# A change to a kernel

A Trainium2 kernel in raw Bass. Each change is traced through the code before it is run; then its result is given, and at the end why.

## The inputs

The reference program's inputs, by name, type and shape:

~~~text
x: float32 [2, 512, 1024]
ctx_4096: float32 [2, 1024, 1024]
L0_attn_attn_qkvw: float32 [1024, 3072]
L0_attn_attn_qkvb: float32 [3072]
L0_attn_attn_ow: float32 [1024, 1024]
L0_attn_attn_ob: float32 [1024]
L0_xattn_x1_scale: float32 [1]
L0_xattn_x1_zp: float32 [1]
L0_xattn_x2_scale: float32 [1]
L0_xattn_x2_zp: float32 [1]
L0_ffn_W_base: float32 [1024, 1024]
L0_ffn_b_base: float32 [1024]
L0_ffn_W_router: float32 [8, 1024]
L0_ffn_A: float32 [8, 16, 1024]
L0_ffn_B: float32 [8, 1024, 16]
~~~

## The kernel

This version passes the check below. Parts that the changes do not touch are left out, as marked.

~~~python
import concourse.bass as bass
from concourse import mybir
from concourse.alu_op_type import AluOpType as ALU
from contextlib import ExitStack
def decoder_layer(nc, xT, x, wqkv, qkvb, ow, ob, ctx_in, scales, wbT, bb, art, bt, out):
    f32, f32r, bf16, u32 = mybir.dt.float32, mybir.dt.float32r, mybir.dt.bfloat16, mybir.dt.uint32
    ACT = mybir.ActivationFunctionType
    AX = mybir.AxisListType.X
    P = 128
    H = x.shape[1]
    TOK = x.shape[0]
    NB = ctx_in.shape[0]
    S = TOK // NB
    KT = H // P
    HD = 32
    HPG = P // HD
    G = H // P
    QT = S // P
    NS = HPG * QT
    UNITS = G * NB
    SM_SCALE = float(HD) ** -0.5
    NE = 8
    ER = art.shape[2] - NE
# ... lines 24 to 29 left out
    NT = TOK // P
    PACK_INC = 6 * 16
    FIRST = KT - 1
    es = ExitStack()
    with es:
        KB = 1024
# ... lines 36 to 44 stand in the diff
        q_hi = at("q_hi", 100, [P, S], f32r)
        q_lo = at("q_lo", 102, [P, S], f32r)
        k_hi = at("k_hi", 104, [P, S], f32r)
        k_lo = at("k_lo", 106, [P, S], f32r)
        qp = at("qp", 108, [P, 2, HPG, S], f32r)
        kp = at("kp", 124, [P, 2, HPG, S], f32r)
        probs = at("probs", 140, [P, HPG, QT, S], f32)
        v_nat = at("v_nat", 172, [P, 2, QT, P], f32)
        vT = at("vT", 176, [P, S], f32)
# ... lines 54 to 56 left out
        r_all = at("r_all", 186, [P, S], f32)
        ctxs = at("ctxs", 188, [P, S], f32)
# ... lines 59 to 62 left out
        c_raw = at("c_raw", 192, [P, H], f32)
        ob_sb = at("ob_sb", 200, [P, H], f32)
        c_q = at("c_q", 204, [P, H], bf16)
# ... lines 66 to 75 left out
        c2 = at("c2", 64, [P, NB, KT, H], bf16)
        c1T = at("c1T", 96, [P, 2, KT, P], bf16)
        cx_raw = [at(f"cx_raw{q}", off, [P, KT, P], f32) for q, off in enumerate((88, 92, 100, 104))]
        homes = [(192, 196), (80, 84), (108, 112), (116, 120)]
        cx_hi = [at(f"cx_hi{q}", a, [P, KT, P], f32r) for q, (a, _) in enumerate(homes)]
        cx_lo = [at(f"cx_lo{q}", b, [P, KT, P], f32r) for q, (_, b) in enumerate(homes)]
        quant = at("quant", 140, [P, H], f32)
# ... lines 83 to 103 stand in the diff
        banks = [es.enter_context(nc.psum_tensor(f"bank{i}", [P, 512], f32)) for i in range(8)]
        PROJ0, PROJ1, ST0, CTX = 0, 1, 4, 6
        MAX = (2, 3, 7)
        def rows_bank(s):
            return CTX if isinstance(s, int) and s == UNITS else PROJ0
# ... lines 109 to 115 left out
        ctx_d = nc.dram_tensor("ctx_scratch", [H, TOK], f32).ap()
        c2_d = nc.dram_tensor("c2_scratch", [NB * KT, P, H], bf16).ap()
        x2_d = nc.dram_tensor("x2_scratch", [TOK, H], f32).ap()
        r_d = nc.dram_tensor("r_scratch", [NS, P], f32).ap()
        r_heads = r_d.rearrange("(j t) q -> j (t q)", t=QT)
        ow_v = ow.rearrange("(k p) n -> p k n", p=P)
        wb_v = wbT.rearrange("(k p) n -> p k n", p=P)
        ctx_v = ctx_d.rearrange("(k p) t -> p k t", p=P)
        ctx_tiles = ctx_in.rearrange("b (k p) n -> (b k) p n", p=P)
        names = """x_hi_ok x_lo_ok wq_hi wq_lo bias_in const_in w_in w_hi_ok w_split proj_done hi_ok lo_ok vT_ok vt_mm v_ok
        max_mm rowmax m_mm m_hi_ok m_ok shift_in st_mm exp_ok sum_ok pv_mm r_ok r_mm r_row_ok r_out r_in ctx_ok
        ctx_out const_ok idb_ok ctxq_in ctxq_1 ctxq_2 ctxq_ok c2_out ow_hi ow_lo wb_in const_w
        cs_mm corr_ok sc_ok
        cx_pool cx_hi_ok cx_lo_ok cx_split cx7_hi cx7_lo xr_ok a_half a_mm r1_half r1_ok st1 mv1 ve1 rstd1 nm1 x1_ok qp1 qp2 c1_ok tr_mm c1T_ok
        b_mm k1 kc_ok x1c_ok t_ok r2_ok st2 mv2 ve2 rstd2 nm2 x2_ok
        bt_in bt_hi_ok bt_ok art_in wb_hi wb_lo_even wb_lo_odd xt_mm xt_ok xthi_ok xtlo_ok h_mm rv1 rv2 rv3 re_ok
        rw1 weights comb_ok hw_ok hwt_mm hwthi_ok hwtlo_ok c_mm c_half xb_ok r3_ok st3 mv3 ve3 rstd3 nm3
        wv_hi o_ok o_first o_second r3_half passed plus_ok scale_q w_scaled""".split()
        sem = {n: es.enter_context(nc.semaphore(n)) for n in names}
        big_in = [[es.enter_context(nc.semaphore(f"big_in{b}_{k}")) for k in range(KT)] for b in range(NB)]
        c2_in = [es.enter_context(nc.semaphore(f"c2_in{b}")) for b in range(NB)]
# ... lines 137 to 165 left out
        def wait_alone(eng, semaphore, value):
            eng.wait_ge(semaphore, value)
            eng.sem_inc(sem["passed"], 1)
        def bank(i, lo=0, hi=512):
            return banks[i][:, lo:hi]
# ... lines 171 to 177 stand in the diff
                load_x(0, k)
                if k == 0:
                    sp.dma_start(bias[:, :, :], qkvb).then_inc(sem["bias_in"], 16)
            sp.dma_start(w_raw[:, 2], wqkv[0, :, 2]).then_inc(wv_in, 16)
            for k in range(KT):
# ... lines 183 to 185 left out
            def pack(s, par, j, which):
                rows = slice(j * HD, (j + 1) * HD)
# ... lines 188 to 190 left out
                    parts = ((kp, 0, k_hi), (kp, PACK_HI2, k_hi), (kp, PACK_LO, k_lo))
                if not isinstance(s, int) or s >= 2:
                    sp.wait_ge(sem["st_mm"], NS * (s - 2) + QT * (j + 1))
                for dst, row, src in parts:
                    sp.dma_start(dst[row:row + HD, par, j, :].bitcast(f32), src[rows, :].bitcast(f32)).then_inc(packed[j], 16)
# ... lines 196 to 202 stand in the diff
            def load_tile(n):
                q, ks = n % 2, KT - 1 if n < NT // 2 else KT
                if 4 <= n < 6:
                    sp.wait_ge(sem["cx_lo_ok"], n - 1)
                elif n >= 6:
                    sp.wait_ge(sem["cx_split"], n - 5)
                sp.dma_start(cx_raw[raw_home(n)][:, 0:ks], ctx_v[:, 0:ks, n * P:(n + 1) * P]).then_inc(by_parity["a_in"][q], 16)
            def store_context(u, q, gu):
                wait_alone(sp, sem["ctx_ok"], u + 1)
                sp.dma_start(ctx_d[bass.ds(gu * P, P), q * S:(q + 1) * S], ctxs[:, :]).then_inc(sem["ctx_out"], 16)
# ... lines 213 to 217 left out
            def spread_recip(u):
# ... lines 219 to 221 left out
                for j in range(HPG):
                    sp.dma_start(r_all[j * HD:(j + 1) * HD, :], r_heads[j:j + 1, :].to_broadcast([HD, S])).then_inc(sem["r_in"], 16)
# ... lines 224 to 228 left out
            def step(s, par, g):
# ... lines 230 to 281 left out
                if isinstance(s, int) and s == 1:
                    sp.dma_start(ob_sb[:, :], ob.rearrange("(a n) -> a n", a=1).to_broadcast([P, H])).then_inc(sem["const_w"], 16)
# ... lines 284 to 327 left out
            sp.wait_ge(sem["ctx_out"], 16 * (UNITS - 1))
            load_tile(4)
            sp.wait_ge(sem["a_mm"], 2)
            load_c2(1)
# ... lines 332 to 338 stand in the diff
            load_tile(7)
            store_x2(1)
            load_x2(0, 0)
            load_residual(6)
            store_x2(2)
            load_x2(1, 1)
            load_residual(7)
# ... lines 346 to 358 stand in the diff
            load_x2(3, 1)
            store(0, 0)
            store_x2(7)
            store(1, 1)
            for q in range(2):
                sp.wait_ge(by_parity["x2_out"][q], 16 * NT // 2)
            with sp.Fori(2, NT // 2) as i:
# ... lines 366 to 369 left out
            store(NT - 2, 0)
            for half, done in ((1, "o_second"), (0, "o_first")):
                cols = slice(half * 512, (half + 1) * 512)
                sp.wait_ge(sem[done], 1)
                sp.dma_start(out[(NB * S - P):NB * S, cols], r3[:, 1, cols]).then_inc(by_parity["o_out"][1], 16)
            for q in range(2):
                sp.wait_ge(by_parity["o_out"][q], 16 * NT // 2 + 16 * q)
        @block.tensor
        def _(pe):
            def split_mm(dst, lhs, rhs, k, last_k, first=None):
                for n, (a, b) in enumerate(((0, 0), (0, 1), (1, 0))):
# ... lines 381 to 384 left out
            def out_group(n, h, k):
                if k == 0 and h == 0:
                    if n < NT // 2:
                        pe.wait_ge(sem["cx_lo_ok"], n + 1)
                    else:
                        pe.wait_ge(sem["cx_split"], n + 1 - NT // 2)
# ... lines 391 to 398 left out
                    if n == 6:
                        pe.wait_ge(sem["corr_ok"], NB)
# ... lines 401 to 404 left out
                        pe.wait_ge(sem["exp_ok"], NS * UNITS)
                if n == 0:
                    pe.wait_ge(sem["ow_lo"], h * KT + k + 1)
                if k == KT - 1 and n < NT // 2:
# ... lines 409 to 422 stand in the diff
                    if not isinstance(s, int) or s >= 2:
                        pe.wait_ge(sem["m_ok"], s - 1)
                    if isinstance(s, int) and s == 1:
                        pe.wait_ge(sem["const_ok"], 1)
# ... lines 427 to 429 left out
                def project(n):
                    piece, k = n // KT, n % KT
                    dst = bank(ST0 if (first or second) and piece == 2 else PROJ1 if piece != 1 else PROJ0)
                    if first:
                        if piece == 0:
                            pe.wait_ge(sem["x_lo_ok"], k + 1)
# ... lines 436 to 447 left out
                        if piece == 1:
                            pe.wait_ge(sem["v_ok"], s)
                        if piece == 2:
                            pe.wait_ge(sem["lo_ok"], 2 * s + 1)
# ... lines 452 to 458 stand in the diff
                    j, t = n // QT, n % QT
                    if t == 0:
                        pe.wait_ge(packed[j], PACK_INC * s)
                    if n >= 2 and isinstance(s, int) and s == UNITS:
# ... lines 463 to 591 left out
            def context_product(m):
# ... lines 593 to 597 left out
                if m == NT - 1:
                    pe.wait_ge(sem["xt_ok"], 2)
                for h in range(2):
                    for k in range(KT):
                        mm = nc.tensor.matmul(bank(product_banks[h]), c1T[:, m % 2, k, :], c2[:, m // (NT // 2), k, h * 512:(h + 1) * 512],
                                              start=(k == 0), stop=(k == KT - 1))
                mm.then_inc(sem["b_mm"], 1)
            def transpose_x2(n, par, i):
                pe.wait_ge(by_parity["x2_in"][par], 16 * (i + 1))
                if isinstance(n, int) and n == 0:
                    pe.wait_ge(sem["r1_ok"], NT - 1)
                    into = first_x2_banks
                else:
                    pe.wait_ge(sem["xt_ok"], n)
                    into = x2_banks
                    if isinstance(n, int) and n <= 2:
                        pe.wait_ge(sem["t_ok"], NT - 2 + n)
# ... lines 615 to 617 left out
            def hidden(n):
                pe.wait_ge(sem["xt_ok"], n + 1)
                if isinstance(n, int) and n == 0:
                    pe.wait_ge(sem["art_in"], 16)
                else:
                    pe.wait_ge(sem["hw_ok"], n)
                for k in range(KT):
                    mm = nc.tensor.matmul(banks[hidden_bank][:, 0:ER + NE], x2T[:, k, :], art_sb[:, k, :], start=(k == 0), stop=(k == KT - 1))
                mm.then_inc(sem["h_mm"], 1)
            def base(n, par, h, more=True):
                if h == 0:
# ... lines 629 to 631 left out
                    elif n == 1:
                        pe.wait_ge(sem["r1_ok"], NT)
                for k in range(KT):
                    if not more and k == 2:
                        experts(n, par, (0,))
# ... lines 637 to 643 stand in the diff
                    pe.wait_ge(sem["hwtlo_ok"], n)
                    if isinstance(n, int) and n == 1:
                        pe.wait_ge(sem["c1T_ok"], NT)
                else:
                    pe.wait_ge(sem["c1T_ok"], NT - 1)
                nc.tensor.transpose(banks[hw_bank][:, 0:P], hw[:, :], ident[:, :]).then_inc(sem["hwt_mm"], 1)
            def experts(n, par, halves=(0, 1)):
                pe.wait_ge(sem["hwtlo_ok"], n + 1)
                if isinstance(n, int) and n == 0:
                    pe.wait_ge(sem["bt_ok"], 1)
                for h in halves:
                    cols = slice(h * 512, (h + 1) * 512)
                    mm = split_mm(bank(base_banks[par][h]), (hwT_hi[:, :], hwT_lo[:, :]), (bt_hi[:, cols], bt_lo[:, cols]), 0, 0, first=False)
                mm.then_inc(sem["c_mm" if h else "c_half"], 1)
            def last_step(n, par, i, more):
# ... lines 659 to 665 left out
                if isinstance(n, int) and n == 0:
                    pe.wait_ge(sem["hwtlo_ok"], 1)
                    transpose_c1(NT - 1)
                experts(n, par, (0, 1) if more else (1,))
                if isinstance(n, int) and n == 0:
                    context_product(NT - 1)
# ... lines 672 to 700 left out
            with pe.Fori(1, NT // 2 - 1) as i:
                last_step(2 * i, 0, i, True)
                last_step(2 * i + 1, 1, i, True)
            last_step(NT - 2, 0, NT // 2 - 1, True)
            last_step(NT - 1, 1, NT // 2 - 1, False)
# ... lines 706 to 715 stand in the diff
            act.wait_ge(wv_in, 16)
            nc.scalar.activation(w_hi[:, 2].rearrange("p k c -> p (k c)"), w_raw[:, 2].rearrange("p k c -> p (k c)"), ACT.Identity).then_inc(sem["wv_hi"], 1)
            def step(s, par, g):
                proj, maxima, finish = stages(s)
                prev = not isinstance(s, int) or s >= 1
# ... lines 721 to 740 left out
                def pack_first_keys(j):
                    rows = slice(j * HD, (j + 1) * HD)
# ... lines 743 to 748 left out
                if proj:
# ... lines 750 to 754 left out
                    nc.scalar.activation(vT[:, :], bank(ST0 if isinstance(s, int) and s <= 1 else PROJ1), ACT.Identity,
# ... lines 756 to 767 left out
            def split_cx(n):
                q = n % 2
                act.wait_ge(by_parity["a_in"][q], 16 * (n // 2 + 1))
                act.wait_ge(sem["a_mm"], n - 1)
                nc.scalar.activation(cx_hi[2 + q][:].rearrange("p k c -> p (k c)"), cx_raw[raw_home(n)][:].rearrange("p k c -> p (k c)"), ACT.Identity).then_inc(sem["cx_hi_ok"], 1)
            def normalise_x1(n):
                act.wait_ge(sem["nm1"], n + 1)
                nc.scalar.activation(x1s[n % 4][:, :], x1s[n % 4][:, :], ACT.Identity, scale=mv[:, 3 * (n % 2), 2:3], bias=mv[:, 3 * (n % 2), 3:4]).then_inc(sem["x1_ok"], 1)
# ... lines 776 to 781 left out
            def centre_c1(n):
# ... lines 783 to 789 left out
                nc.scalar.activation(c1[:, :], quant[:, :], ACT.Identity, bias=consts[:, 3:4], accum_out=c1_sum[:, n % 2:n % 2 + 1]).then_inc(sem["c1_ok"], 1)
            def copy_c1T(m):
                act.wait_ge(sem["tr_mm"], m + 1)
                if m >= 2:
                    act.wait_ge(sem["b_mm"], m - 1)
                nc.scalar.activation(c1T[:, m % 2].rearrange("p k c -> p (k c)"), banks[c1_bank][:, :].bitcast(bf16), ACT.Copy).then_inc(sem["c1T_ok"], 1)
            def scale_product(m):
                act.wait_ge(sem["b_mm"], m + 1)
# ... lines 798 to 800 left out
                for h in range(2):
                    last = nc.scalar.activation(qtmp[:, m % 2, h * 512:(h + 1) * 512], bank(product_banks[h]), ACT.Identity,
                                                scale=sc[:, 5:6], bias=kcol[:, 1:2])
                last.then_inc(sem["t_ok"], 1)
            def normalise_x2(m):
# ... lines 806 to 820 stand in the diff
                    act.wait_ge(sem["h_mm"], n)
                    act.wait_ge(sem["xtlo_ok"], n)
                for h in range(2):
                    mm = nc.scalar.activation(x2T[:, 4 * h:4 * h + 4, :].rearrange("p k c -> p (k c)"), bank(into[h]), ACT.Copy)
                mm.then_inc(sem["xt_ok"], 1)
            def exp_logits(n):
                act.wait_ge(sem["rv3"], n + 1)
                nc.scalar.activation(rt[:, 8:16], rt[:, 0:8], ACT.Exp, bias=rt[:, 16:17]).then_inc(sem["re_ok"], 1)
            def normalise_out(n, par):
                act.wait_ge(sem["nm3"], n + 1)
                nc.scalar.activation(r3[:, par, :], r3[:, par, :], ACT.Identity, scale=mv[:, 0, 2:3], bias=mv[:, 0, 3:4]).then_inc(sem["o_ok"], 1)
# ... lines 832 to 845 left out
            normalise_x2(0)
            scale_product(1)
            normalise_x2(1)
# ... lines 849 to 852 left out
            centre_c1(4)
            normalise_x2(2)
            split_cx(7)
            copy_c1T(4)
# ... lines 857 to 882 stand in the diff
            normalise_out(0, 0)
            scale_product(7)
            exp_logits(1)
            normalise_x2(7)
            copy_x2T(2)
            normalise_out(1, 1)
            def last_step(n, par, more):
                exp_logits(n)
# ... lines 891 to 895 left out
                nc.scalar.activation(r3[:, par, 0:512], r3[:, par, 0:512], ACT.Identity, scale=mv[:, 0, 2:3], bias=mv[:, 0, 3:4]).then_inc(sem["o_first"], 1)
            with act.Fori(1, NT // 2 - 1) as i:
                last_step(2 * i, 0, True)
                last_step(2 * i + 1, 1, True)
            last_step(NT - 2, 0, True)
            last_step(NT - 1, 1, False)
        @block.gpsimd
        def _(pool):
            def split_w(g_next, piece, done):
                pool.wait_ge(sem["w_in"], 16 * g_next)
                wait_alone(pool, sem["proj_done"], done)
                if piece == 0:
                    nc.gpsimd.tensor_scalar(w_raw[:, 0], w_raw[:, 0], SM_SCALE, 0.0, ALU.mult, ALU.add).then_inc(sem["w_scaled"], 1)
                    wait_alone(pool, sem["w_scaled"], g_next)
                nc.gpsimd.tensor_scalar(w_hi[:, piece], w_raw[:, piece], 1.0, 0.0, ALU.mult, ALU.add).then_inc(sem["w_hi_ok"], 1)
                pool.wait_ge(sem["w_hi_ok"], 3 * g_next + piece + FIRST - 1)
                nc.gpsimd.tensor_tensor(w_lo[:, piece], w_raw[:, piece], w_hi[:, piece].bitcast(f32), ALU.subtract).then_inc(sem["w_split"], 1)
            def split_first_wk(k):
                pool.wait_ge(big_in[0][k], 32)
                nc.gpsimd.tensor_scalar(w_hi[:, 1, k], w_raw[:, 1, k], 1.0, 0.0, ALU.mult, ALU.add).then_inc(sem["w_hi_ok"], 1)
                pool.wait_ge(sem["w_hi_ok"], k + 1)
                nc.gpsimd.tensor_tensor(w_lo[:, 1, k], w_raw[:, 1, k], w_hi[:, 1, k].bitcast(f32), ALU.subtract).then_inc(sem["w_split"], 1)
# ... lines 918 to 927 left out
                split_first_wk(k)
            pool.wait_ge(sem["wv_hi"], 1)
            nc.gpsimd.tensor_tensor(w_lo[:, 2], w_raw[:, 2], w_hi[:, 2].bitcast(f32), ALU.subtract).then_inc(sem["w_split"], 1)
            pool.wait_ge(sem["w_split"], FIRST + 2)
# ... lines 932 to 942 stand in the diff
                second = isinstance(s, int) and s == 1
                if second:
                    split_w(g + 1, 0, 3 * s + 1)
                if proj:
# ... lines 947 to 952 left out
                    nc.gpsimd.tensor_scalar(c_raw[:, :], c_raw[:, :], sc[:, 6:7], sc[:, 3:4], ALU.mult, ALU.add).then_inc(sem["ctxq_1"], 1)
# ... lines 954 to 958 left out
            def split_tile(n):
                home, q, ks = n if n < 2 else 2 + n % 2, n % 2, slice(0, KT - 1)
# ... lines 961 to 969 left out
                nc.gpsimd.tensor_scalar(cx_hi[home][:, ks], cx_raw[raw_home(n)][:, ks], 1.0, 0.0, ALU.mult, ALU.add).then_inc(sem["cx_pool"], 1)
                pool.wait_ge(sem["cx_pool"], n + 1)
                nc.gpsimd.tensor_tensor(cx_lo[home][:, ks], cx_raw[raw_home(n)][:, ks], cx_hi[home][:, ks].bitcast(f32), ALU.subtract).then_inc(sem["cx_lo_ok"], 1)
# ... lines 973 to 980 left out
            def residual(n):
# ... lines 982 to 984 left out
                nc.gpsimd.tensor_tensor(xres[:, n % 2, :], xres[:, n % 2, :], ob_sb[:, :], ALU.add).then_inc(sem["xr_ok"], 1)
            def rstd(ve, ok, n, row):
                pool.wait_ge(sem[ve], n)
                nc.gpsimd.tensor_tensor(mv[:, row, 2:3], mv[:, row, 1:2], consts[:, 0:1], ALU.pow).then_inc(sem[ok], 1)
            def add_correction(m):
                pool.wait_ge(sem["corr_ok"], m // (NT // 2) + 1)
# ... lines 991 to 1000 stand in the diff
                    pool.wait_ge(sem["r3_ok"], n - 1)
                elif n == 1:
                    pool.wait_ge(sem["x1c_ok"], NT)
                nc.gpsimd.tensor_tensor(xb[:, par, :], x2s[:, par, :], bb_sb[:, :], ALU.add).then_inc(sem["xb_ok"], 1)
            def rstd1(n):
                rstd("ve1", "rstd1", n + 1, 3 * (n % 2))
            def rstd2(m):
                rstd("ve2", "rstd2", m + 1, 1 + m % 2)
# ... lines 1009 to 1016 left out
            add_correction(0)
            add_correction(1)
            residual(4)
            add_correction(2)
            rstd1(3)
            residual(5)
            rstd2(0)
            add_correction(3)
            rstd2(1)
            rstd1(4)
            residual(6)
            rstd2(2)
            rstd1(5)
            residual(7)
# ... lines 1031 to 1051 stand in the diff
            rstd("ve3", "rstd3", 2, 0)
            with pool.Fori(1, NT // 2) as i:
                add_bias(2 * i, 0, i)
                rstd("ve3", "rstd3", 2 * i + 1, 0)
                add_bias(2 * i + 1, 1, i)
                rstd("ve3", "rstd3", 2 * i + 2, 0)
        @block.vector
        def _(dve):
            def split_wq(k):
                dve.wait_ge(big_in[0][k], 32)
                nc.vector.tensor_scalar(w_hi[:, 0, k], w_raw[:, 0, k], SM_SCALE, None, ALU.mult).then_inc(sem["wq_hi"], 1)
                dve.wait_ge(sem["wq_hi"], k + 1)
# ... lines 1064 to 1075 stand in the diff
                dve.wait_ge(sem["const_in"], 16 * 4)
                nc.vector.reciprocal(sc[:, 4:5], sc[:, 0:1])
                nc.vector.reciprocal(sc[:, 6:7], sc[:, 2:3])
                nc.vector.tensor_scalar(sc[:, 5:6], sc[:, 0:1], sc[:, 2:3], None, ALU.mult)
                nc.vector.tensor_scalar(sc[:, 7:8], sc[:, 1:2], 0.0, QMAX, ALU.max, ALU.min)
                nc.vector.tensor_scalar(sc[:, 8:9], sc[:, 3:4], 0.0, QMAX, ALU.max, ALU.min).then_inc(sem["sc_ok"], 1)
                dve.wait_ge(sem["sc_ok"], 1)
                nc.vector.tensor_scalar(sc[:, 7:9], sc[:, 7:9], MAGIC, -MAGIC, ALU.add, ALU.add).then_inc(sem["sc_ok"], 1)
                dve.wait_ge(sem["sc_ok"], 2)
                nc.vector.tensor_tensor(sc[:, 9:10], sc[:, 7:8], sc[:, 1:2], ALU.subtract)
                nc.vector.tensor_tensor(sc[:, 10:11], sc[:, 8:9], sc[:, 3:4], ALU.subtract).then_inc(sem["sc_ok"], 1)
                dve.wait_ge(sem["sc_ok"], 3)
                for n in range(2):
                    last = nc.vector.tensor_scalar(consts[:, 1 + n:2 + n], sc[:, 7 + n:8 + n], MAGIC, None, ALU.add)
                last.then_inc(sem["sc_ok"], 1)
                dve.wait_ge(sem["sc_ok"], 4)
            def divide(u):
# ... lines 1093 to 1098 left out
                nc.vector.tensor_tensor(ctxs[:, :], bank(context_bank(u)), r_all[:, :], ALU.mult).then_inc(sem["ctx_ok"], 1)
# ... lines 1100 to 1109 left out
            def step(s, par, g):
                proj, maxima, finish = stages(s)
                begin = isinstance(s, int) and s == 0
                def low(piece):
# ... lines 1114 to 1118 left out
                    nc.vector.tensor_scalar(hi[:, :], bank(PROJ1 if piece == 0 else PROJ0),
                                            bias[:, bass.ds(g, 1), piece:piece + 1].rearrange("p a b -> p (a b)"), None, ALU.add).then_inc(sem["hi_ok"], 1)
                    wait_alone(dve, sem["hi_ok"], 2 * s + piece + 1)
                    nc.vector.scalar_tensor_tensor(lo[:, :], bank(PROJ1 if piece == 0 else PROJ0),
                                                   bias[:, bass.ds(g, 1), piece:piece + 1].rearrange("p a b -> p (a b)"),
                                                   hi[:, :].bitcast(f32), ALU.add, ALU.subtract).then_inc(sem["lo_ok"], 1)
# ... lines 1125 to 1129 left out
                def round_context(s):
                    dve.wait_ge(sem["ctxq_2"], s + 1)
                    nc.vector.tensor_scalar(c_q[:, :], c_raw[:, :], MAGIC, consts[:, 2:3], ALU.add, ALU.subtract).then_inc(sem["ctxq_ok"], 1)
# ... lines 1133 to 1169 left out
                if maxima:
# ... lines 1171 to 1175 left out
                    nc.vector.tensor_tensor(m_row[:, 1, :], banks[rows_bank(s)][0:NS, 0:P], m_row[:, 0, :].bitcast(f32), ALU.subtract).then_inc(sem["m_ok"], 1)
# ... lines 1177 to 1189 left out
            def column_correction(b):
                dve.wait_ge(sem["cs_mm"], b + 1)
                for h in range(2):
                    last = nc.vector.tensor_scalar(corr[:, b, h * 512:(h + 1) * 512], bank(sum_banks[b][h]), sc[:, 9:10], sc[:, 5:6], ALU.mult, ALU.mult)
                last.then_inc(sem["corr_ok"], 1)
            def split_last_group(n):
                home, cols = n if n < 2 else 2 + n % 2, slice(n * P, (n + 1) * P)
                if n == 3:
                    dve.wait_ge(sem["st_mm"], NS * UNITS)
                nc.vector.tensor_copy(cx_hi[home][:, KT - 1, :], ctxs[:, cols]).then_inc(sem["cx7_hi"], 1)
                dve.wait_ge(sem["cx7_hi"], n + 1)
                nc.vector.tensor_tensor(cx_lo[home][:, KT - 1, :], ctxs[:, cols], cx_hi[home][:, KT - 1, :].bitcast(f32), ALU.subtract).then_inc(sem["cx7_lo"], 1)
# ... lines 1202 to 1208 left out
            nc.vector.tensor_scalar(sc[:, 11:12], sc[:, 9:10], sc[:, 10:11], float(H), ALU.mult, ALU.mult).then_inc(sem["sc_ok"], 1)
            nc.vector.tensor_scalar(consts[:, 3:4], consts[:, 1:2], -1.0, None, ALU.mult).then_inc(sem["sc_ok"], 1)
            def split_cx(n):
                q = n % 2
                dve.wait_ge(sem["cx_hi_ok"], n + 1 - NT // 2)
                nc.vector.tensor_tensor(cx_lo[2 + q][:, :], cx_raw[2 + q][:, :], cx_hi[2 + q][:, :].bitcast(f32), ALU.subtract).then_inc(sem["cx_split"], 1)
# ... lines 1215 to 1219 left out
            def aggregate(row, n, a, b, c):
# ... lines 1221 to 1223 left out
                nc.vector.tensor_scalar(mv[:, row, 1:2], mv[:, row, 1:2], EPS, None, ALU.add).then_inc(sem[c], 1)
            def minus_mean(row, n, ok, done):
                dve.wait_ge(sem[ok], n)
                nc.vector.tensor_scalar(mv[:, row, 3:4], mv[:, row, 0:1], mv[:, row, 2:3], -1.0, ALU.mult, ALU.mult).then_inc(sem[done], 1)
            def residual_sum(n):
# ... lines 1229 to 1233 left out
                for h in range(2):
                    cols = slice(h * 512, (h + 1) * 512)
                    dve.wait_ge(sem["a_mm" if h else "a_half"], n + 1)
                    nc.vector.tensor_tensor(x1s[n % 4][:, cols], bank(out_banks[n][h]), xres[:, n % 2, cols], ALU.add).then_inc(sem["r1_ok" if h else "r1_half"], 1)
# ... lines 1238 to 1240 left out
            def quantise(n):
                dve.wait_ge(sem["qp1"], n + 1)
                nc.vector.tensor_scalar(quant[:, :], quant[:, :], QMAX, MAGIC, ALU.min, ALU.add).then_inc(sem["qp2"], 1)
            def row_correction(m):
# ... lines 1245 to 1247 left out
                nc.vector.tensor_scalar(kcol[:, 0:1], c1_sum[:, m % 2:m % 2 + 1], sc[:, 10:11], sc[:, 11:12], ALU.mult, ALU.add).then_inc(sem["k1"], 1)
                dve.wait_ge(sem["k1"], m + 1)
                nc.vector.tensor_scalar(kcol[:, 1:2], kcol[:, 0:1], sc[:, 5:6], None, ALU.mult).then_inc(sem["kc_ok"], 1)
            def add_product(m):
                dve.wait_ge(sem["t_ok"], m + 1)
                dve.wait_ge(sem["x1c_ok"], m + 1)
                nc.vector.tensor_tensor(x1s[m % 4][:, :], x1s[m % 4][:, :], qtmp[:, m % 2, :], ALU.add).then_inc(sem["r2_ok"], 1)
            def product_stats(m):
                dve.wait_ge(sem["r2_ok"], m + 1)
                if m >= 2:
# ... lines 1258 to 1267 stand in the diff
                    dve.wait_ge(sem["c_mm"], n - 1)
                nc.vector.tensor_copy(x2T_hi[par][:].rearrange("p k c -> p (k c)"), x2T[:].rearrange("p k c -> p (k c)")).then_inc(sem["xthi_ok"], 1)
                dve.wait_ge(sem["xthi_ok"], n + 1)
                nc.vector.tensor_tensor(x2T_lo[par][:, :, :], x2T[:, :, :], x2T_hi[par][:, :, :].bitcast(f32), ALU.subtract).then_inc(sem["xtlo_ok"], 1)
            def route(n):
                logits = banks[hidden_bank][:, ER:ER + NE]
                wait_alone(dve, sem["h_mm"], n + 1)
                nc.vector.max(rt[:, 0:8], logits).then_inc(sem["rv1"], 1)
                wait_alone(dve, sem["rv1"], n + 1)
                nc.vector.max_index(ridx[:, :], rt[:, 0:8], logits).then_inc(sem["rv2"], 1)
                nc.vector.tensor_scalar(rt[:, 16:17], rt[:, 0:1], -1.0, None, ALU.mult).then_inc(sem["rv3"], 1)
                dve.wait_ge(sem["rv2"], n + 1)
                nc.vector.tensor_copy(rt[:, 21:23], ridx[:, 0:2]).then_inc(sem["rw1"], 1)
                dve.wait_ge(sem["re_ok"], n + 1)
                nc.vector.tensor_tensor(rt[:, 17:18], rt[:, 8:9], rt[:, 9:10], ALU.add).then_inc(sem["weights"], 1)
                dve.wait_ge(sem["weights"], 4 * n + 1)
                nc.vector.reciprocal(rt[:, 18:19], rt[:, 17:18]).then_inc(sem["weights"], 1)
                dve.wait_ge(sem["weights"], 4 * n + 2)
                nc.vector.tensor_scalar(rt[:, 19:21], rt[:, 8:10], rt[:, 18:19], SCALING, ALU.mult, ALU.mult).then_inc(sem["weights"], 1)
                dve.wait_ge(sem["weights"], 4 * n + 3)
                dve.wait_ge(sem["rw1"], n + 1)
                for e in range(2):
                    last = nc.vector.tensor_scalar(rt[:, 24 + 8 * e:32 + 8 * e], iota[:, :], rt[:, 21 + e:22 + e], rt[:, 19 + e:20 + e],
                                                   ALU.is_equal, ALU.mult)
                last.then_inc(sem["weights"], 1)
                dve.wait_ge(sem["weights"], 4 * n + 4)
                nc.vector.tensor_tensor(rt[:, 24:32], rt[:, 24:32], rt[:, 32:40], ALU.add).then_inc(sem["comb_ok"], 1)
                dve.wait_ge(sem["comb_ok"], n + 1)
                if not isinstance(n, int) or n >= 1:
                    dve.wait_ge(sem["hwt_mm"], n)
                nc.vector.tensor_tensor(hw[:, :].rearrange("p (e r) -> p e r", r=R), banks[hidden_bank][:, 0:ER].rearrange("p (e r) -> p e r", r=R),
                                        rt[:, 24:32].unsqueeze(2).to_broadcast([P, NE, R]), ALU.mult).then_inc(sem["hw_ok"], 1)
            def split_hw(n):
# ... lines 1301 to 1305 left out
                nc.vector.tensor_tensor(hwT_lo[:, :], banks[hw_bank][:, 0:P], hwT_hi[:, :].bitcast(f32), ALU.subtract).then_inc(sem["hwtlo_ok"], 1)
            def first_mean(n):
                minus_mean(3 * (n % 2), n + 1, "rstd1", "nm1")
            def second_mean(m):
                minus_mean(1 + m % 2, m + 1, "rstd2", "nm2")
            residual_sum(0)
            first_mean(0)
            split_last_group(3)
            dve.wait_ge(sem["cx7_lo"], NT // 2)
            divide(UNITS - 1)
            dve.wait_ge(sem["sc_ok"], 6)
            quantise(0)
            residual_sum(1)
            first_mean(1)
            row_correction(0)
            quantise(1)
            residual_sum(2)
            first_mean(2)
            column_correction(0)
            split_cx(4)
            quantise(2)
            residual_sum(3)
            split_cx(5)
            first_mean(3)
            add_product(0)
            row_correction(1)
            product_stats(0)
            quantise(3)
# ... lines 1334 to 1336 left out
            product_stats(1)
# ... lines 1338 to 1340 left out
            first_mean(4)
            add_product(2)
            row_correction(3)
            product_stats(2)
            quantise(4)
            second_mean(2)
            residual_sum(5)
# ... lines 1348 to 1353 stand in the diff
            product_stats(3)
# ... lines 1355 to 1388 stand in the diff
                if not isinstance(n, int) or n >= 2:
                    dve.wait_ge(by_parity["o_out"][par], 16 * i)
                for h in range(2):
                    cols = slice(h * 512, (h + 1) * 512)
                    last = nc.vector.tensor_tensor(r3[:, par, cols], bank(base_banks[par][h]), xb[:, par, cols], ALU.add)
# ... lines 1394 to 1399 left out
            def last_step(n, par, i, more):
                route(n)
# ... lines 1402 to 1409 left out
                for h in range(2):
                    cols = slice(h * 512, (h + 1) * 512)
                    dve.wait_ge(sem["c_mm" if h else "c_half"], n + 1 if h else 1)
                    nc.vector.tensor_tensor(r3[:, par, cols], bank(base_banks[par][h]), xb[:, par, cols], ALU.add).then_inc(sem["r3_ok" if h else "r3_half"], 1)
                    dve.wait_ge(sem["r3_ok" if h else "r3_half"], n + 1 if h else 1)
                    last = nc.vector.bn_stats(st[:, 0, h, :], r3[:, par, cols])
# ... lines 1416 to 1419 left out
                nc.vector.tensor_scalar(r3[:, par, 512:1024], r3[:, par, 512:1024], mv[:, 0, 2:3], mv[:, 0, 3:4], ALU.mult, ALU.add).then_inc(sem["o_second"], 1)
# ... lines 1421 to 1424 left out
            route(1)
            product_stats(7)
# ... lines 1427 to 1430 left out
            with dve.Fori(1, NT // 2 - 1) as i:
                last_step(2 * i, 0, i, True)
                last_step(2 * i + 1, 1, i, True)
            last_step(NT - 2, 0, NT // 2 - 1, True)
            last_step(NT - 1, 1, NT // 2 - 1, False)
def kernel(x, ctx_4096, L0_attn_attn_qkvw, L0_attn_attn_qkvb, L0_attn_attn_ow, L0_attn_attn_ob,
# ... lines 1437 to 1441 left out
    P = 128
    B, S, H = x.shape
    G = H // P
    c = np.ascontiguousarray
    x2d = np.asarray(x).reshape(B * S, H)
    arrays = {
        "xT": c(x2d.T),
# ... lines 1449 to 1455 left out
        "wbT": c(np.asarray(L0_ffn_W_base).T),
        "bb": c(L0_ffn_b_base),
    }
    E, R, _ = L0_ffn_A.shape
    ar = np.concatenate([np.asarray(L0_ffn_A).reshape(E * R, H), np.asarray(L0_ffn_W_router)], axis=0)
    arrays["art"] = c(ar.T.reshape(G, P, E * R + E).transpose(1, 0, 2))
    arrays["bt"] = c(np.asarray(L0_ffn_B).transpose(0, 2, 1).reshape(E * R, H))
    nc = bacc.Bacc("TRN2", target_bir_lowering=False, num_devices=1)
    aps = [nc.dram_tensor(f"in_{n}", a.shape, mybir.dt.from_np(a.dtype), kind="ExternalInput").ap() for n, a in arrays.items()]
    out = nc.dram_tensor("out", (B * S, H), mybir.dt.float32, kind="ExternalOutput").ap()
    decoder_layer(nc, *aps, out)
    r = run_bass_kernel_spmd(nc, [{f"in_{n}": a for n, a in arrays.items()}], core_ids=[0])
    return r.results[0]["out"].reshape(B, S, H)
~~~

## The check

Each version is built for the chip and then run in the instruction-level simulator with its race detector on. The run must end, and the outputs must be finite and agree with the reference within bounds. A version can fail by a data race, a semaphore race, a deadlock, NaN or inf, wrong values, a read of memory that it has not written, or a refusal by the build. The simulator fills memory that was never written with NaN and refuses most reads of bytes that still belong to an earlier tile.

## Change 1, to the kernel above

~~~diff
--- before.py
+++ after.py
@@ -36,9 +36,9 @@
         base = 16512
         def at(name, off, shape, dt):
             return nc.alloc_sbuf_tensor_at(name, shape, dt, offset=base + int(off * KB))
-        big_hi = at("big_hi", 0, [P, KT, H], f32r)
-        big_lo = at("big_lo", 32, [P, KT, H], f32r)
-        big_raw = at("big_raw", 32, [P, KT, H], f32)
+        big_hi = at("big_hi", 0, [P, NB, KT, S], f32r)
+        big_lo = at("big_lo", 32, [P, NB, KT, S], f32r)
+        big_raw = at("big_raw", 32, [P, NB, KT, S], f32)
         w_hi = at("w_hi", 64, [P, 3, KT, P], f32r)
         w_lo = at("w_lo", 76, [P, 3, KT, P], f32r)
         w_raw = at("w_raw", 88, [P, 3, KT, P], f32)
@@ -83,21 +83,23 @@
         qtmp = at("qtmp", 132, [P, 2, H], f32)
         xres = at("xres", 124, [P, 2, H], f32)
         x1s = [at(f"x1s{q}", off, [P, H], f32) for q, off in enumerate((176, 172, 148, 152))]
-        wb_raw = at("wb_raw", 156, [P, KT, H // 2], f32)
+        wb_raw = [at(f"wb_raw{h}", off, [P, KT, S], f32) for h, off in enumerate((156, 32))]
+        wb_lo = [at(f"wb_lo{h}", off, [P, KT, S], f32r) for h, off in enumerate((156, 32))]
+        wb_hi = [at(f"wb_hi{h}", off, [P, KT, S], f32r) for h, off in enumerate((64, 16))]
         corr = at("corr", 180, [P, NB, H], f32)
         c1 = at("c1", 188, [P, H], bf16)
         c1_sum = at("c1_sum", 191.75, [P, 2], f32)
-        x2T = at("x2T", 64, [P, KT, P], f32)
-        x2T_hi = [at(f"x2T_hi{q}", 68 + 4 * q, [P, KT, P], f32r) for q in range(2)]
-        x2T_lo = [at(f"x2T_lo{q}", off, [P, KT, P], f32r) for q, off in enumerate((76, 104))]
+        x2T = at("x2T", 0, [P, KT, P], f32)
+        x2T_hi = [at(f"x2T_hi{q}", 4 + 4 * q, [P, KT, P], f32r) for q in range(2)]
+        x2T_lo = [at(f"x2T_lo{q}", off, [P, KT, P], f32r) for q, off in enumerate((12, 104))]
         art_sb = at("art_sb", 108, [P, KT, ER + NE], f32)
-        bt_hi = at("bt_hi", 112.25, [P, H], f32r)
-        bt_lo = at("bt_lo", 116.25, [P, H], f32r)
+        bt_hi = at("bt_hi", 100, [P, H], f32r)
+        bt_lo = at("bt_lo", 144, [P, H], f32r)
         hw = at("hw", 120.5, [P, ER], f32)
         hwT_hi = at("hwT_hi", 121, [P, P], f32r)
         hwT_lo = at("hwT_lo", 121.5, [P, P], f32r)
         r3 = at("r3", 124, [P, 2, H], f32)
-        bt_raw = at("bt_raw", 100, [P, H], f32)
+        bt_raw = at("bt_raw", 144, [P, H], f32)
         xb = at("xb", 180, [P, 2, H], f32)
         x2s = at("x2s", 192, [P, 2, H], f32)
         bb_sb = at("bb_sb", 200, [P, H], f32)
@@ -171,7 +173,7 @@
         @block.sync
         def _(sp):
             def load_x(b, k):
-                sp.dma_start(big_raw[:, k, b * S:(b + 1) * S], xT[k * P:(k + 1) * P, b * S:(b + 1) * S]).then_inc(big_in[b][k], 16)
+                sp.dma_start(big_raw[:, b, k], xT[k * P:(k + 1) * P, b * S:(b + 1) * S]).then_inc(big_in[b][k], 16)
             wq_v = wqkv.rearrange("g p a k c -> g p (a k c)")
             for k in range(KT):
                 sp.dma_start(w_raw[:, 0:2, k], wqkv[0, :, 0:2, k]).then_inc(big_in[0][k], 16)
@@ -196,7 +198,7 @@
             def load_ow(h, projected):
                 sp.wait_ge(sem["proj_done"], projected)
                 for k in range(0, KT, KT // 2):
-                    sp.dma_start(big_raw[:, k:k + KT // 2, h * S:(h + 1) * S], ow_v[:, k:k + KT // 2, h * S:(h + 1) * S]).then_inc(big_in[h][k], 16)
+                    sp.dma_start(big_raw[:, h, k:k + KT // 2], ow_v[:, k:k + KT // 2, h * S:(h + 1) * S]).then_inc(big_in[h][k], 16)
             def load_c2(b):
                 sp.wait_ge(sem["c2_out"], 16 * KT * (b + 1))
                 sp.dma_start(c2[:, b], c2_d[b * KT:(b + 1) * KT].rearrange("k p n -> p k n")).then_inc(c2_in[b], 16)
@@ -332,7 +334,8 @@
             load_tile(5)
             load_residual(4)
             for k in range(KT):
-                sp.dma_start(wb_raw[:, k], wbT[k * P:(k + 1) * P, 0:S]).then_inc(sem["wb_in"], 16)
+                sp.dma_start(wb_raw[0][:, k], wbT[k * P:(k + 1) * P, 0:S]).then_inc(sem["wb_in"], 16)
+            sp.dma_start(bt_raw[:, :], bt).then_inc(sem["bt_in"], 16)
             load_tile(6)
             load_residual(5)
             store_x2(0)
@@ -346,13 +349,12 @@
             store_x2(3)
             sp.wait_ge(sem["xr_ok"], NT)
             sp.dma_start(bb_sb[:, :], bb.rearrange("(a n) -> a n", a=1).to_broadcast([P, H])).then_inc(sem["bt_in"], 16)
+            sp.wait_ge(sem["a_mm"], NT - 1)
+            sp.dma_start(art_sb[:, :, :], art).then_inc(sem["art_in"], 16)
+            sp.wait_ge(sem["a_half"], NT)
+            for k in range(0, KT, KT // 2):
+                sp.dma_start(wb_raw[1][:, k:k + KT // 2], wb_v[:, k:k + KT // 2, S:2 * S]).then_inc(sem["wb_in"], 16)
             store_x2(4)
-            sp.wait_ge(sem["cx_split"], NT // 2)
-            sp.dma_start(bt_raw[:, :], bt).then_inc(sem["bt_in"], 16)
-            sp.wait_ge(sem["a_mm"], NT)
-            sp.dma_start(art_sb[:, :, :], art).then_inc(sem["art_in"], 16)
-            for k in range(0, KT, KT // 2):
-                sp.dma_start(big_raw[:, k:k + KT // 2, S:2 * S], wb_v[:, k:k + KT // 2, S:2 * S]).then_inc(big_in[1][k], 16)
             store_x2(5)
             load_x2(2, 0)
             store_x2(6)
@@ -409,14 +411,13 @@
                     pe.wait_ge(sem["cx7_lo"], n + 1)
                 home = n if n < 2 else 2 + n % 2
                 mm = split_mm(bank(out_banks[n][h]), (cx_hi[home][:, k, :], cx_lo[home][:, k, :]),
-                              (big_hi[:, k, h * 512:(h + 1) * 512], big_lo[:, k, h * 512:(h + 1) * 512]), k, KT - 1)
+                              (big_hi[:, h, k], big_lo[:, h, k]), k, KT - 1)
                 if k == KT - 1:
                     mm.then_inc(sem["a_mm" if h else "a_half"], 1)
             def step(s, par, g):
                 proj, maxima, finish = stages(s)
                 first = isinstance(s, int) and s == 0
                 second = isinstance(s, int) and s == 1
-                cols = slice(par * S, (par + 1) * S)
                 def transpose_v():
                     pe.wait_ge(sem["vT_ok"], s)
                     pe.wait_ge(sem["lo_ok"], 2 * s)
@@ -452,7 +453,7 @@
                     if second and piece == 0:
                         pe.wait_ge(sem["x_lo_ok"], KT + k + 1)
                     mm = split_mm(dst, (w_hi[:, piece, k, :], w_lo[:, piece, k, :]),
-                                  (big_hi[:, k, cols], big_lo[:, k, cols]), k, KT - 1)
+                                  (big_hi[:, par, k], big_lo[:, par, k]), k, KT - 1)
                     if k == KT - 1:
                         mm.then_inc(sem["proj_done"], 1)
                 def score(n):
@@ -637,7 +638,7 @@
                     if isinstance(n, int) and n == 0:
                         pe.wait_ge(sem["wb_lo_odd" if k % 2 else "wb_lo_even"], h * KT // 2 + k // 2 + 1)
                     split_mm(bank(base_banks[par][h]), (x2T_hi[par][:, k, :], x2T_lo[par][:, k, :]),
-                             (big_hi[:, k, h * 512:(h + 1) * 512], big_lo[:, k, h * 512:(h + 1) * 512]), k, -1)
+                             (wb_hi[h][:, k], wb_lo[h][:, k]), k, -1)
             def transpose_hw(n):
                 pe.wait_ge(sem["hw_ok"], n + 1)
                 if not isinstance(n, int) or n >= 1:
@@ -706,10 +707,9 @@
         @block.scalar
         def _(act):
             def split_x(b, ks):
-                cols = slice(b * S, (b + 1) * S)
                 for k in ks:
                     act.wait_ge(big_in[b][k], 32 - 16 * b)
-                    nc.scalar.activation(big_hi[:, k, cols], big_raw[:, k, cols], ACT.Identity).then_inc(sem["x_hi_ok"], 1)
+                    nc.scalar.activation(big_hi[:, b, k], big_raw[:, b, k], ACT.Identity).then_inc(sem["x_hi_ok"], 1)
             split_x(0, range(KT))
             act.wait_ge(sem["bias_in"], 16)
             nc.scalar.activation(bias[:, :, 0], bias[:, :, 0], ACT.Copy, scale=SM_SCALE).then_inc(sem["scale_q"], 1)
@@ -806,15 +806,12 @@
                 act.wait_ge(sem["nm2"], m + 1)
                 nc.scalar.activation(qtmp[:, m % 2, :], x1s[m % 4][:, :], ACT.Identity, scale=mv[:, 1 + m % 2, 2:3], bias=mv[:, 1 + m % 2, 3:4]).then_inc(sem["x2_ok"], 1)
             def round_wb(h, k):
-                cols = slice(h * 512, (h + 1) * 512)
+                act.wait_ge(sem["wb_in"], 16 * (KT + 2 * h))
                 if h == 0:
-                    act.wait_ge(sem["wb_in"], 16 * KT)
-                    act.wait_ge(sem["a_half"], NT)
-                    raw = wb_raw[:, k, :]
+                    act.wait_ge(sem["b_mm"], NT // 2)
                 else:
-                    act.wait_ge(big_in[1][k // 4 * 4], 48)
-                    raw = big_raw[:, k, cols]
-                nc.scalar.activation(big_hi[:, k, cols], raw, ACT.Identity).then_inc(sem["wb_hi"], 1)
+                    act.wait_ge(sem["a_mm"], NT)
+                nc.scalar.activation(wb_hi[h][:, k], wb_raw[h][:, k], ACT.Identity).then_inc(sem["wb_hi"], 1)
             def copy_x2T(n, into=x2_banks):
                 act.wait_ge(sem["xt_mm"], n + 1)
                 if not isinstance(n, int) or n >= 1:
@@ -857,26 +854,26 @@
             scale_product(3)
             normalise_x1(5)
             centre_c1(5)
+            for k in range(KT):
+                round_wb(0, k)
             normalise_x2(3)
             copy_c1T(5)
             scale_product(4)
             normalise_x1(6)
             centre_c1(6)
             normalise_x2(4)
-            for k in range(KT):
-                round_wb(0, k)
             copy_c1T(6)
+            for k in range(4):
+                round_wb(1, k)
             scale_product(5)
             copy_x2T(0, first_x2_banks)
             normalise_x1(7)
             scale_product(6)
+            for k in range(4, KT):
+                round_wb(1, k)
             exp_logits(0)
             centre_c1(7)
-            for k in range(4):
-                round_wb(1, k)
             normalise_x2(5)
-            for k in range(4, KT):
-                round_wb(1, k)
             normalise_x2(6)
             copy_x2T(1)
             copy_c1T(7)
@@ -932,11 +929,10 @@
             nc.gpsimd.memset(kp[SHIFT:SHIFT + 2, :, :, :].bitcast(f32), 1.0).then_inc(sem["plus_ok"], 1)
             pool.wait_ge(sem["plus_ok"], 1)
             def split_ow(h, k):
-                cols = slice(h * S, (h + 1) * S)
                 pool.wait_ge(big_in[h][k // 4 * 4], 48 - 16 * h)
-                nc.gpsimd.tensor_scalar(big_hi[:, k, cols], big_raw[:, k, cols], 1.0, 0.0, ALU.mult, ALU.add).then_inc(sem["ow_hi"], 1)
+                nc.gpsimd.tensor_scalar(big_hi[:, h, k], big_raw[:, h, k], 1.0, 0.0, ALU.mult, ALU.add).then_inc(sem["ow_hi"], 1)
                 pool.wait_ge(sem["ow_hi"], h * KT + k + 1)
-                nc.gpsimd.tensor_tensor(big_lo[:, k, cols], big_raw[:, k, cols], big_hi[:, k, cols].bitcast(f32), ALU.subtract).then_inc(sem["ow_lo"], 1)
+                nc.gpsimd.tensor_tensor(big_lo[:, h, k], big_raw[:, h, k], big_hi[:, h, k].bitcast(f32), ALU.subtract).then_inc(sem["ow_lo"], 1)
             def step(s, par, g):
                 proj, maxima, finish = stages(s)
                 split = proj and par == 1 and (not isinstance(s, int) or s < UNITS - 1)
@@ -991,10 +987,8 @@
                 pool.wait_ge(sem["qp1"], m + 1)
                 nc.gpsimd.tensor_tensor(x1s[m % 4][:, :], x1s[m % 4][:, :], corr[:, m // (NT // 2), :], ALU.add).then_inc(sem["x1c_ok"], 1)
             def split_wb(h, k):
-                cols = slice(h * 512, (h + 1) * 512)
                 pool.wait_ge(sem["wb_hi"], h * KT + k + 1)
-                raw = big_raw[:, k, cols] if h else wb_raw[:, k, :]
-                nc.gpsimd.tensor_tensor(big_lo[:, k, cols], raw, big_hi[:, k, cols].bitcast(f32), ALU.subtract).then_inc(sem["wb_lo_odd"], 1)
+                nc.gpsimd.tensor_tensor(wb_lo[h][:, k], wb_raw[h][:, k], wb_hi[h][:, k].bitcast(f32), ALU.subtract).then_inc(sem["wb_lo_odd"], 1)
             def add_bias(n, par, i):
                 pool.wait_ge(by_parity["x2_in"][par], 16 * (i + 1))
                 if not isinstance(n, int) or n >= 2:
@@ -1031,21 +1025,21 @@
             add_correction(4)
             add_correction(5)
             rstd2(3)
+            for k in range(1, KT, 2):
+                split_wb(0, k)
             rstd1(6)
             add_correction(6)
             rstd2(4)
-            for k in range(1, KT, 2):
-                split_wb(0, k)
             rstd1(7)
+            split_wb(1, 1)
+            split_wb(1, 3)
+            add_correction(7)
+            rstd2(5)
+            split_wb(1, 5)
+            split_wb(1, 7)
+            rstd2(6)
             pool.wait_ge(sem["bt_in"], 32)
             add_bias(0, 0, 0)
-            rstd2(5)
-            add_correction(7)
-            split_wb(1, 1)
-            split_wb(1, 3)
-            rstd2(6)
-            split_wb(1, 5)
-            split_wb(1, 7)
             add_bias(1, 1, 0)
             rstd("ve3", "rstd3", 1, 0)
             rstd2(7)
@@ -1064,12 +1058,11 @@
                 nc.vector.scalar_tensor_tensor(w_lo[:, 0, k], w_raw[:, 0, k], SM_SCALE, w_hi[:, 0, k].bitcast(f32),
                                                ALU.mult, ALU.subtract).then_inc(sem["wq_lo"], 1)
             def split_x(b, ks):
-                cols = slice(b * S, (b + 1) * S)
                 for k in ks:
                     if b == 0:
                         split_wq(k)
                     dve.wait_ge(sem["x_hi_ok"], b * KT + k + 1)
-                    nc.vector.tensor_tensor(big_lo[:, k, cols], big_raw[:, k, cols], big_hi[:, k, cols].bitcast(f32), ALU.subtract).then_inc(sem["x_lo_ok"], 1)
+                    nc.vector.tensor_tensor(big_lo[:, b, k], big_raw[:, b, k], big_hi[:, b, k].bitcast(f32), ALU.subtract).then_inc(sem["x_lo_ok"], 1)
             split_x(0, range(KT))
             dve.wait_ge(sem["scale_q"], 1)
             def quant_constants():
@@ -1258,10 +1251,8 @@
                     dve.wait_ge(sem["x2_ok"], m - 1)
                 stats(x1s[m % 4], 1 + m % 2, m + 1, "st2", "mv2", "ve2")
             def split_wb(h, k):
-                cols = slice(h * 512, (h + 1) * 512)
                 dve.wait_ge(sem["wb_hi"], h * KT + k + 1)
-                raw = big_raw[:, k, cols] if h else wb_raw[:, k, :]
-                nc.vector.tensor_tensor(big_lo[:, k, cols], raw, big_hi[:, k, cols].bitcast(f32), ALU.subtract).then_inc(sem["wb_lo_even"], 1)
+                nc.vector.tensor_tensor(wb_lo[h][:, k], wb_raw[h][:, k], wb_hi[h][:, k].bitcast(f32), ALU.subtract).then_inc(sem["wb_lo_even"], 1)
             def split_x2T(n, par):
                 dve.wait_ge(sem["xt_ok"], n + 1)
                 if not isinstance(n, int) or n >= 2:
@@ -1348,6 +1339,11 @@
             split_cx(7)
             first_mean(5)
             column_correction(1)
+            dve.wait_ge(sem["bt_in"], 16)
+            dve.wait_ge(sem["cx_split"], NT // 2)
+            nc.vector.tensor_copy(bt_hi[:, :], bt_raw[:, :]).then_inc(sem["bt_hi_ok"], 1)
+            dve.wait_ge(sem["bt_hi_ok"], 1)
+            nc.vector.tensor_tensor(bt_lo[:, :], bt_raw[:, :], bt_hi[:, :].bitcast(f32), ALU.subtract).then_inc(sem["bt_ok"], 1)
             quantise(5)
             add_product(3)
             row_correction(4)
@@ -1355,34 +1351,32 @@
             second_mean(3)
             residual_sum(6)
             first_mean(6)
+            split_wb(0, 0)
+            split_wb(0, 2)
             add_product(4)
             row_correction(5)
             quantise(6)
             product_stats(4)
             second_mean(4)
-            for k in range(0, KT, 2):
-                split_wb(0, k)
+            split_wb(0, 4)
+            split_wb(0, 6)
             residual_sum(7)
+            first_mean(7)
+            split_wb(1, 0)
             add_product(5)
             row_correction(6)
-            first_mean(7)
             split_x2T(0, 0)
+            split_wb(1, 2)
+            quantise(7)
             product_stats(5)
-            quantise(7)
             second_mean(5)
-            route(0)
             add_product(6)
             row_correction(7)
-            split_wb(1, 0)
-            split_wb(1, 2)
-            product_stats(6)
+            route(0)
             split_wb(1, 4)
             split_wb(1, 6)
+            product_stats(6)
             second_mean(6)
-            dve.wait_ge(sem["bt_in"], 32)
-            nc.vector.tensor_copy(bt_hi[:, :], bt_raw[:, :]).then_inc(sem["bt_hi_ok"], 1)
-            dve.wait_ge(sem["bt_hi_ok"], 1)
-            nc.vector.tensor_tensor(bt_lo[:, :], bt_raw[:, :], bt_hi[:, :].bitcast(f32), ALU.subtract).then_inc(sem["bt_ok"], 1)
             def output_sum(n, par, i):
                 dve.wait_ge(sem["c_mm"], n + 1)
                 dve.wait_ge(sem["xb_ok"], n + 1)
~~~

### Trace

**Step 1. Hunks in order.**
- `big_hi`, `big_lo`, `big_raw` become `[P, NB, KT, S]`: the same 32 KiB each, half-major.
- `wb_raw`, `wb_lo`, `wb_hi` become pairs at 156/32, 156/32 and 64/16. `x2T`, `x2T_hi`, `x2T_lo[0]` move to 0–16; `bt_hi` to 100; `bt_lo` and `bt_raw` to 144.
- `load_x` and `load_ow` are reindexed.
- SP: the `bt_raw` load moves up (`bt_in`); the `art_sb` load waits `a_mm` NT-1; the second wb half waits `a_half` NT and counts on `wb_in`; all of it stands before `store_x2(4)`.
- PE: operands are reindexed; `base` reads `wb_hi`/`wb_lo`.
- ACT: `split_x` is reindexed, `round_wb` gets new waits, and its calls move.
- Pool: `split_ow` and `split_wb` are reindexed; the tail order changes.
- DVE: `split_x` and `split_wb` are reindexed; the bt split moves up; the tail is reordered.

**Step 2. Reindexing.** With KT=8, S=512, NB=2, half h of `big_hi` is 16h to 16h+16 KiB, and of `big_lo` 32+16h to 48+16h. `big_hi[:, par, k]` is `[P, 512]`, the same shape as the former column slice. `load_ow` writes `big_raw[:, h, k:k+4]` from a `[P, 4, 512]` source. Every printed reader uses the new indices, so the values agree.

**Step 3. Does `wb_hi[0]` (64–80) overwrite live `c2`?** `c2[:, 0]` is exactly 64–80 and is read by `context_product(m)` for m<4. `round_wb(0, k)` holds `act.wait_ge(sem["b_mm"], NT // 2)`, that is 4. The ACT order has `scale_product(3)` before it, which already waited `b_mm` 4. The overlay is safe and the wait costs nothing.

**Step 4. The second wb half.** `wb_raw[1]` at 32–48 is `big_lo` half 0, read by `out_group(n, 0, k)`. SP waits `a_half` 8, and the Trainium skill's TensorE page says matmuls complete in program order, so those eight h=0 groups are over. `wb_hi[1]` at 16–32 is `big_hi` half 1, guarded by `act.wait_ge(sem["a_mm"], NT)`. Both are ordered.

**Step 5. Can `wb_in` >= 128 be met by the later two DMAs?** The DMA page warns that counts of two in-flight DMAs mix. The later pair follows `store_x2(3)` on SP, which has to follow `x2_ok` 4 (its body is left out), hence `normalise_x2(3)`, which stands after all of `round_wb(0, k)` on ACT. The 128 wait has passed by then. The second wait, 16·10 = 160, is the full count. Likewise `bt_in` >= 16 on DVE precedes `second_mean(3)`, which feeds `normalise_x2(3)`, and so precedes the `bb_sb` load. Neither is ambiguous.

**Step 6. `x2T` at 0–16 over `big_hi` half 0.** `copy_x2T(0, ...)` follows `round_wb(1, 0..3)` on ACT, which waited `a_mm` 8. `split_x2T(0, 0)` then waits `xt_ok` 1. No ow reader remains.

**Step 7. `bt_hi`, `bt_lo`, `art_sb`.** `bt_hi` at 100–104 is `cx_raw[2]`, last read by the split of tile 6; `dve.wait_ge(sem["cx_split"], NT // 2)` covers it. `bt_raw` at 144–148 lies between `quant` (140–144) and `x1s[2]` (148–152); its load stands directly behind the `wb_raw[0]` loads, which overlay later heads of `probs`. The PE order of those heads is left out. `art_sb` starts at 108, on home 2, whose last tile is 6, and `a_mm` 7 ends tile 6. Nothing adverse appears in print.

**Step 8. The moved ACT and pool calls, for circular waits.** ACT: `round_wb(0)` needs the first wb load and `b_mm` 4, both early. Pool `split_wb(0, 1..7)` needs `wb_hi` 8 at most, supplied without help from pool. DVE `split_wb(0, 0)` needs `wb_hi` 1, supplied after `centre_c1(5)`, which needs `quantise(5)`, earlier on DVE. Pool `split_wb(1, 3)` needs `wb_hi` 12, from `round_wb(1, 3)`. The PE order around `out_group(7)` is left out. No cycle here.

**Step 9. DVE tail by hand, new order.** After `second_mean(4)`: `split_wb(0, 4)`, `split_wb(0, 6)`, `residual_sum(7)`, `first_mean(7)`, `split_wb(1, 0)`, `add_product(5)`, `row_correction(6)`, `split_x2T(0, 0)`, `split_wb(1, 2)`, `quantise(7)`, `product_stats(5)`, `second_mean(5)`, `add_product(6)`, `row_correction(7)`, `route(0)`. Before, `route(0)` stood ahead of `add_product(6)` and `row_correction(7)`. Does `row_correction(7)` need anything that `route(0)` releases?

It reads `c1_sum[:, m % 2:m % 2 + 1]`, for m=7 column 1. That column is written by `centre_c1(7)` on ACT through `accum_out=c1_sum[:, n % 2:n % 2 + 1]`, with `c1_ok` incremented. The wait lines 1245–1247 are left out. In the passing order, the neighbouring DVE waits are `t_ok` 7 and `x1c_ok` 7 in `add_product(6)`, and `re_ok`, `h_mm` and `hwt_mm` conditions in `route(0)`; none implies `centre_c1(7)`, which stands after `exp_logits(0)`. So in a race-free version the wait for `centre_c1(7)` can only be inside `row_correction`.

**Step 10. The other side of that wait.** The new ACT order is `normalise_x1(7)`, `scale_product(6)`, `round_wb(1, 4..7)`, `exp_logits(0)`, `centre_c1(7)`. `exp_logits(0)` begins `act.wait_ge(sem["rv3"], n + 1)`, that is `rv3` >= 1. The first `rv3` increment is in `route(0)`: `nc.vector.tensor_scalar(rt[:, 16:17], ...).then_inc(sem["rv3"], 1)`.

DVE holds at `row_correction(7)` for `centre_c1(7)`; ACT holds at `exp_logits(0)` for `rv3`, which DVE issues only after `row_correction(7)`. Each engine's stream is in order, so neither passes. Formerly `route(0)` came first, released `exp_logits(0)` and then `centre_c1(7)`.

**Step 11. Could another call break the ring?** `rv3` is incremented only in `route`, and `route(0)` is its first call. `c1_sum` column 1 for m=7 has one writer. `quantise(7)` stood before `route(0)` in both versions, so its `qp1` 8 comes from before `exp_logits(0)`. The ring stays closed on every schedule.

**Step 12. Weighing.** The memory overlays of steps 3 to 7 are guarded by printed waits, apart from the unseen PE order. The certain fault is the DVE/ACT cycle of steps 9 and 10, which depends on no timing. If the hidden wait were absent the result would be a race instead, but the passing version rules that out. The forecast is a hang with DVE in `row_correction(7)` and ACT in `exp_logits(0)`.

Verdict before the run: it deadlocks (chance of passing: 4 in 100).

### Result

The version deadlocked.

~~~text
DeadlockException: Deadlock detected!
simulate(): machine quiescent with 7 timeline(s) still parked — deadlock:
  Core 0: DVE waits for ACT, ACT waits for DVE.
  The program has branches, so an instruction said to be still to come may never run.
  Core 0: DVE is stuck at I-6285 (EventSemaphore, just before kernel.py:1241): c1_ok (Sem165) is 7 and must be >= 8. ACT I-4629 (Activation, kernel.py:790) would add 1, but comes 2 instructions after I-4625, where ACT is stuck.
  Core 0: ACT is stuck at I-4625 (Activation, kernel.py:825): rv3 (Sem194) is 0 and must be >= 1. DVE I-6295 (TensorScalarPtr, kernel.py:1269) would add 1, but comes 7 instructions after I-6285, where DVE is stuck; 5 more instructions would add to it.
  Core 0: PE is stuck at I-3217 (EventSemaphore, just before kernel.py:650): hw_ok (Sem199) is 0 and must be >= 1. DVE I-6311 (TensorTensor, kernel.py:1289) would add 1, but comes 16 instructions after I-6285, where DVE is stuck; 5 more instructions would add to it.
  Core 0: SP is stuck at I-804 (DMACopy, kernel.py:302): x2_ok (Sem179) is 5 and must be >= 6. ACT I-4631 (Activation, kernel.py:807) would add 1, but comes 3 instructions after I-4625, where ACT is stuck; 2 more instructions would add to it.
  Core 0: PL is stuck at I-5050 (TensorTensor, kernel.py:984): ve2 (Sem176) is 6 and must be >= 7. DVE I-6324 (TensorScalarPtr, kernel.py:1217) would add 1, but comes 24 instructions after I-6285, where DVE is stuck; 1 more instruction would add to it.
~~~

## Trying a fix

Steps 9 and 10 found it: DVE, at the `c1_ok` wait of `row_correction(7)` (7, needs 8), precedes `route(0)`; ACT, at `exp_logits(0)` (`rv3` 0, needs 1), precedes `centre_c1(7)`. `route(0)` must come first; swapping the adjacent calls leaves ACT's order alone.

~~~diff
--- before.py
+++ after.py
@@ -1372,6 +1372,6 @@
             second_mean(5)
             add_product(6)
+            route(0)
             row_correction(7)
-            route(0)
             split_wb(1, 4)
             split_wb(1, 6)
~~~

`route(0)` now supplies `rv3` 1 and `hw_ok` 1 without needing `c1_ok` 8, so ACT reaches `centre_c1(7)` and then DVE passes `row_correction(7)`. `add_product(6)` still precedes both, so its `t_ok` 7 still guards `kcol`. Pool's `rstd2(6)` waits only for `product_stats(6)`, now reachable. The risk is a race in the new overlays or a later cycle through left-out PE and tail lines that the hang hid; none shows in the printed lines. Chance of passing: 85 in 100.

The patched version passed the check.

The pass confirms that `route(0)` runs ahead of `row_correction(7)` with no second fault in the simulator; the patched version was not run on a chip. It cures the ring and gives up one line of the change: `row_correction(7)` again follows `route(0)`'s `re_ok` wait. "`route(0)` must come first" is too strong: `centre_c1(7)` ahead of `exp_logits(0)` on ACT would likely break the ring too, its opening waits being left out.

## Why change 1 failed

The deciding rule comes from the code and the message: two waits can never be met when the increment that each one lacks lies behind the other in its engine's order. Before the change, ACT had the same order of these two calls, and DVE's `route(0)` ahead of `row_correction(7)` protected it. The Trainium skill's PSUM page calls the ScalarE and VectorE queues strict FIFO, so a chip would hang too; not run.

The trace in hindsight. Steps 9 and 10 decided it, naming both blocked calls. Step 9 rested on the left-out wait of `row_correction`, reached by inference; the message confirms it.

Step 9 is false in "`re_ok`, `h_mm` and `hwt_mm` conditions in `route(0)`": for n=0 the `hwt_mm` wait is skipped. Step 8 is false in "supplied without help from pool": `normalise_x1(5)`, ahead of `round_wb(0, k)` on ACT, needs `rstd1(5)` from Pool, which stands earlier there, so no ring follows.

The `probs` overlay and the PE order of steps 7 and 8 rested on left-out lines; the patched version's pass settles them for the simulator.

To carry over. When calls are reordered on one engine of a hand-synchronised kernel, take each call that now stands ahead of one it used to follow, whether it was moved or was passed over, as `row_correction(7)` was here. List the semaphores it waits on, follow their producers through the other engines, and check that nothing at or ahead of a producing instruction waits for an increment that is now issued after that call.
